# Head-interleaved tile loads, merged head-stacking transfers, and a separate residual copy of x

A Trainium2 kernel in raw Bass, reviewed for correctness before it was run.

## The reference

~~~python
import numpy as np
import jax
import jax.numpy as jnp
def _softmax(x, axis=-1):
    return jax.nn.softmax(x, axis=axis)
def _gelu(x):
    return jax.nn.gelu(x, approximate=True)
def _silu(x):
    return jax.nn.silu(x)
def _sigmoid(x):
    return jax.nn.sigmoid(x)
def _layernorm(x, axis=-1, eps=1e-05):
    m = jnp.mean(x, axis=axis, keepdims=True)
    v = jnp.var(x, axis=axis, keepdims=True)
    return (x - m) / jnp.sqrt(v + eps)
def _scatter_add(tgt, idx, src, axis=0):
    return tgt.at[idx].add(src)
def _segment_sum(src, seg, n):
    return jax.ops.segment_sum(src, seg, n)
kernel_name = 'mk_xattn_ffn_d1_seqx_r4_92d52c'
def setup_inputs(seed: int=0):
    np.random.seed(seed)
    _w = jnp.asarray
    def _rec_inputs():
        import jax
        import jax.numpy as jnp
        _rk = jax.random.key(seed)
        x = 7.22e-05 + 1 * jax.random.normal(jax.random.fold_in(_rk, 1), (16, 256, 512), jnp.float32)
        _lenS = 256 - jax.random.randint(jax.random.fold_in(_rk, 7), (16,), 0, max(1, 256 // 4) + 1, jnp.int32)
        _lenS2 = 256 - jax.random.randint(jax.random.fold_in(_rk, 8), (16,), 0, max(1, 256 // 4) + 1, jnp.int32)
        _ctx_2048P = jax.random.normal(jax.random.fold_in(_rk, 11), (16, 16, 512), jnp.float32)
        _ctx_2048c = jax.random.dirichlet(jax.random.fold_in(_rk, 511), 0.3 * jnp.ones((16,), jnp.float32), (16, 256))
        _ctx_2048t = jnp.einsum('bsk,bkd->bsd', _ctx_2048c, _ctx_2048P)
        _ctx_2048t = _ctx_2048t * jax.lax.rsqrt(jnp.mean(jnp.square(_ctx_2048t)) + 1e-12) * 0.953939
        ctx_2048 = 4.13588e-05 + 0.999923 * (_ctx_2048t + 0.3 * jax.random.normal(jax.random.fold_in(_rk, 611), (16, 256, 512), jnp.float32))
        return (x, ctx_2048)
    x, ctx_2048 = _rec_inputs()
    def _L0_xattn_setup():
        import jax, jax.numpy as jnp
        import numpy as np
        N_HEAD = 8
        key = jax.random.key(seed)
        k1, k2, k3 = jax.random.split(key, 3)
        b, d, m = (4, 256, 512)
        c, n = (256, 512)
        q = jax.random.normal(k1, (b, d, m), dtype=jnp.float32)
        k = jax.random.normal(k2, (d // d * b, d, n), dtype=jnp.float32).reshape(b, d, n)
        v = jax.random.normal(k3, (b, c, n), dtype=jnp.float32)
        return {'q': q, 'k': k, 'v': v}
    _L0_xattn_all = _L0_xattn_setup()
    _L0_xattn_in = {k: v for k, v in _L0_xattn_all.items() if k in ()}
    del _L0_xattn_all
    def _L0_ffn_setup():
        import jax, jax.numpy as jnp
        import numpy as np
        D_MODEL = 512
        D_FF = 2048
        def _act_quant(x):
            scale = 127.0 / jnp.clip(jnp.max(jnp.abs(x), axis=-1, keepdims=True), 1e-05)
            xq = jnp.clip(jnp.round(x * scale), -128.0, 127.0) / scale
            return x + jax.lax.stop_gradient(xq - x)
        def _weight_quant(w):
            scale = 1.0 / jnp.clip(jnp.mean(jnp.abs(w)), 1e-05)
            wq = jnp.clip(jnp.round(w * scale), -1.0, 1.0) / scale
            return w + jax.lax.stop_gradient(wq - w)
        def _bitlinear(x, w):
            return jnp.einsum('bsd,fd->bsf', _act_quant(x), _weight_quant(w))
        key = jax.random.key(seed)
        k_x, k_w1, k_w2 = jax.random.split(key, 3)
        x = jax.random.normal(k_x, (4, 1024, D_MODEL), dtype=jnp.float32)
        W1 = jax.random.normal(k_w1, (D_FF, D_MODEL), dtype=jnp.float32) / np.sqrt(D_MODEL)
        W2 = jax.random.normal(k_w2, (D_MODEL, D_FF), dtype=jnp.float32) / np.sqrt(D_FF)
        return {'x': x, 'W1': W1, 'W2': W2}
    _L0_ffn_all = _L0_ffn_setup()
    _L0_ffn_in = {k: v for k, v in _L0_ffn_all.items() if k in ('W1', 'W2')}
    del _L0_ffn_all
    return {'x': x, 'ctx_2048': ctx_2048, 'L0_ffn_W1': _L0_ffn_in['W1'], 'L0_ffn_W2': _L0_ffn_in['W2']}
def reference(x, ctx_2048, L0_ffn_W1, L0_ffn_W2):
    import jax
    import jax.numpy as jnp
    def _L0_xattn_ref(q, k, v):
        import jax, jax.numpy as jnp
        import numpy as np
        N_HEAD = 8
        b, d, m = q.shape
        c = v.shape[1]
        h = N_HEAD
        qh = q.reshape(b * h, d // h, m)
        kh = k.reshape(b * h, d // h, -1)
        vh = v.reshape(b * h, c // h, -1)
        scale = 1.0 / jnp.sqrt(jnp.asarray(d // h, dtype=q.dtype))
        qk = jnp.einsum('bdm,bdn->bmn', qh, kh) * scale
        sm = jax.nn.softmax(qk, axis=-1)
        ret = jnp.einsum('bmn,bcn->bcm', sm, vh)
        return ret.reshape(b, c, m)
    def _L0_ffn_ref(x, W1, W2):
        import jax, jax.numpy as jnp
        import numpy as np
        D_MODEL = 512
        D_FF = 2048
        def _act_quant(x):
            scale = 127.0 / jnp.clip(jnp.max(jnp.abs(x), axis=-1, keepdims=True), 1e-05)
            xq = jnp.clip(jnp.round(x * scale), -128.0, 127.0) / scale
            return x + jax.lax.stop_gradient(xq - x)
        def _weight_quant(w):
            scale = 1.0 / jnp.clip(jnp.mean(jnp.abs(w)), 1e-05)
            wq = jnp.clip(jnp.round(w * scale), -1.0, 1.0) / scale
            return w + jax.lax.stop_gradient(wq - w)
        def _bitlinear(x, w):
            return jnp.einsum('bsd,fd->bsf', _act_quant(x), _weight_quant(w))
        h = jax.nn.silu(_bitlinear(x, W1))
        return _bitlinear(h, W2)
    x = x + _L0_xattn_ref(_layernorm(x, axis=-1), ctx_2048, ctx_2048)
    x = x + _L0_ffn_ref(_layernorm(x, axis=-1), L0_ffn_W1, L0_ffn_W2)
    return x
_drawn_inputs = setup_inputs
def setup_inputs(seed=0):
    import zlib
    import numpy as np
    out = dict(_drawn_inputs(seed))
    spreads = {}
    factors = {}
    for name, (base, spread) in spreads.items():
        noise = np.random.default_rng([zlib.crc32(name.encode()), seed]).standard_normal(out[name].shape)
        drawn = base * np.exp(spread * noise) if base else spread * noise
        out[name] = jnp.asarray(drawn.astype(out[name].dtype))
    for name, factor in factors.items():
        out[name] = (out[name] * factor).astype(out[name].dtype)
    return out
~~~

## The kernel before

This version passed the check below.

~~~python
import concourse.bass as bass
from concourse import mybir
from contextlib import ExitStack
B, S, D = 16, 256, 512
HEADS = 8
DH = S // HEADS
F = 2048
P = 128
TILES = B * S // P
TH = P // DH
NC = D // P
UNITS = NC * TH
FC = F // D
FG = F // P
RING = 4
STACK = 16 * 3 * TH
EPS = 1e-5
MAGIC = 12582912.0
LEVELS = 127.0
SCALE = DH ** -0.5
class Slot:
    def __init__(self, i, b, looped):
        self.i, self.b, self.looped = i, b, looped
    def has(self, off):
        return self.looped or 0 <= RING * self.i + self.b + off < TILES
    def at(self, per_tile, off, more):
        return self.i * (RING * per_tile) + (per_tile * (self.b + off) + more)
    def lap(self, off, each):
        return self.i * each + each * ((self.b + off) // RING + 1)
    def ring(self, off):
        return (self.b + off) % RING
def wait(engine, sem, slot, per_tile, off, more):
    value = slot.at(per_tile, off, more)
    if slot.looped or value > 0:
        engine.wait_ge(sem, value)
def wait_alone(engine, sem, slot, per_tile, off, more, passed):
    wait(engine, sem, slot, per_tile, off, more)
    if slot.looped:
        engine.sem_inc(passed, 1)
def build(nc, x, ctx_in, w1, w2, out):
    f32 = mybir.dt.float32
    f16 = mybir.dt.float16
    ALU = mybir.AluOpType
    ACT = mybir.ActivationFunctionType
    AX = mybir.AxisListType
    x_t = x.rearrange("b (t p) d -> (b t) p d", p=P)
    c_t = ctx_in.rearrange("b (t p) d -> (b t) p d", p=P)
    o_t = out.rearrange("b (t p) d -> (b t) p d", p=P)
    w1_v = w1.rearrange("(g p) d -> p g d", p=P)
    w2_v = w2.rearrange("(g p) f -> p g f", p=P)
    stack = ExitStack()
    with stack:
        def sb(name, shape, dt):
            return stack.enter_context(nc.sbuf_tensor(name, shape, dt))
        def pb(name, shape, dt):
            return stack.enter_context(nc.psum_tensor(name, shape, dt))
        def sem(name):
            return stack.enter_context(nc.semaphore(name))
        xs = sb("xs", [P, RING, D], f32)
        cs = sb("cs", [P, RING, D], f32)
        xn = sb("xn", [P, 2, D], f32)
        qh = sb("qh", [P, 2, D], f16)
        ql = sb("ql", [P, 2, D], f16)
        kh = sb("kh", [P, 2, D], f16)
        kl = sb("kl", [P, 2, D], f16)
        ks = sb("ks", [P, RING, TH, D], f16)
        qs = sb("qs", [P, RING, TH, D], f16)
        vt = sb("vt", [P, 2, NC, P], f32)
        probs = sb("probs", [P, 2, TH, D], f32)
        pvs = sb("pvs", [P, 2, D], f32)
        dns = sb("dns", [P, 2, D], f32)
        rden = sb("rden", [P, D], f32)
        att = sb("att", [P, 2, D], f32)
        x1 = sb("x1", [P, RING, D], f32)
        xn2 = sb("xn2", [P, D], f32)
        xqm = sb("xqm", [P, D], f32)
        xqt = sb("xqt", [P, NC, P], f16)
        th = sb("th", [P, 2, D], f32)
        hu = sb("hu", [P, F], f32)
        hqt = sb("hqt", [P, FG, P], f16)
        ys = sb("ys", [P, 2, D], f32)
        wraw = sb("wraw", [P, F * D // P], f32)
        w1t = sb("w1t", [P, NC, F], f16)
        w2t = sb("w2t", [P, FG, D], f16)
        mx = sb("mx", [P, RING, UNITS], f32)
        cparts = sb("cparts", [P, RING, 2, UNITS], f16)
        crow = sb("crow", [2 * UNITS, 2, P], f16)
        bn1 = sb("bn1", [P, RING, 6], f32)
        mv1 = sb("mv1", [P, RING, 2], f32)
        sm1 = sb("sm1", [P, RING, 8], f32)
        bn2 = sb("bn2", [P, RING, 6], f32)
        mv2 = sb("mv2", [P, RING, 2], f32)
        sm2 = sb("sm2", [P, RING, 8], f32)
        hmx = sb("hmx", [P, RING, FC], f32)
        sm3 = sb("sm3", [P, RING, 8], f32)
        wst = sb("wst", [P, 2, 12], f32)
        half = sb("half", [P, 1], f32)
        ones = sb("ones", [P, DH], f32)
        idf = sb("idf", [P, P], f32)
        idh = sb("idh", [P, P], f16)
        NEGMU, VEPS, RSTD, GABS, GALL, GC, INVG, ESC = range(8)
        AM, AMC, RQ, SQ, HZ = range(3, 8)
        HMAX, HS, HR, QS, FO = range(5)
        st = [pb(f"st{k}", [P, D], f32) for k in range(2)]
        mxp = [pb(f"mxp{k}", [P, D], f32) for k in range(2)]
        pv = pb("pv", [P, D], f32)
        dn = pb("dn", [P, D], f32)
        bank_a = pb("bank_a", [P, D], f32)
        bank_b = pb("bank_b", [P, D], f32)
        x_loaded = [sem(f"x_loaded{r}") for r in range(RING)]
        c_loaded = [sem(f"c_loaded{r}") for r in range(RING)]
        k_stacked = [sem(f"k_stacked{r}") for r in range(RING)]
        q_stacked = [sem(f"q_stacked{r}") for r in range(RING)]
        c_stacked = [sem(f"c_stacked{r}") for r in range(RING)]
        y_stored = [sem(f"y_stored{r}") for r in range(2)]
        consts = sem("consts")
        consts0 = sem("consts0")
        passed = sem("passed")
        ln1 = sem("ln1")
        LN1 = 9
        ln1p = sem("ln1p")
        kh_done = sem("kh_done")
        qh_done = sem("qh_done")
        mx_done = sem("mx_done")
        max_done = sem("max_done")
        cpart_done = sem("cpart_done")
        ct_done = sem("ct_done")
        ct_evac = sem("ct_evac")
        vt_done = sem("vt_done")
        vt_evac = sem("vt_evac")
        st_done = sem("st_done")
        exp_done = sem("exp_done")
        pv_done = sem("pv_done")
        pv_evac = sem("pv_evac")
        ln2 = sem("ln2")
        LN2 = 14
        ln2p = sem("ln2p")
        xqt_done = sem("xqt_done")
        xqt_evac = sem("xqt_evac")
        f1_done = sem("f1_done")
        tanh_done = sem("tanh_done")
        gate_done = sem("gate_done")
        hmax = sem("hmax")
        HM = 9
        hq_done = sem("hq_done")
        ht_done = sem("ht_done")
        ht_evac = sem("ht_evac")
        f2_done = sem("f2_done")
        y_done = sem("y_done")
        w_loaded = [sem(f"w_loaded{k}") for k in range(2)]
        w_abs = sem("w_abs")
        w_step = sem("w_step")
        WS = 7
        w_sum = sem("w_sum")
        w_t = sem("w_t")
        w_evac = sem("w_evac")
        block = stack.enter_context(nc.Block())
        @block.sync
        def _(sp):
            def load(slot, off):
                r = slot.ring(off)
                wait_alone(sp, ln2p, slot, 4, off - RING, 1, passed)
                t = slot.at(1, off, 0)
                sp.dma_start(xs[:, r, :], x_t[t, :, :]).then_inc(x_loaded[r], 16)
                sp.dma_start(cs[:, r, :], c_t[t, :, :]).then_inc(c_loaded[r], 16)
            def run(slot, loads=True):
                if slot.has(2):
                    r, k = slot.ring(2), slot.ring(2) % 2
                    wait_alone(sp, st_done, slot, UNITS, 2 - RING, UNITS, passed)
                    wait(sp, ln1, slot, LN1, 2, 9)
                    for g, part in enumerate((kh, kl, kh)):
                        for h in range(TH):
                            sp.dma_start(ks[DH * g:DH * (g + 1), r, h, :], part[DH * h:DH * (h + 1), k, :]).then_inc(k_stacked[r], 16)
                    wait(sp, ln1p, slot, 4, 2, 4)
                    for g, part in enumerate((qh, qh, ql)):
                        for h in range(TH):
                            sp.dma_start(qs[DH * g:DH * (g + 1), r, h, :], part[DH * h:DH * (h + 1), k, :]).then_inc(q_stacked[r], 16)
                if slot.has(3) and loads:
                    load(slot, 3)
                if slot.has(1):
                    r, k = slot.ring(1), slot.ring(1) % 2
                    wait(sp, ct_evac, slot, 1, 1, 1)
                    for part in range(2):
                        sp.dma_start(qs[3 * DH + part:3 * DH + part + 1, r, :, :].rearrange("o h (c m) -> o (h c) m", m=P),
                                     crow[UNITS * part:UNITS * (part + 1), k, :]).then_inc(c_stacked[r], 16)
                if slot.has(-2):
                    wait_alone(sp, y_done, slot, 1, -2, 1, passed)
                    sp.dma_start(o_t[slot.at(1, -2, 0), :, :], ys[:, slot.ring(-2) % 2, :]).then_inc(y_stored[slot.ring(-2) % 2], 16)
            for r in range(2):
                sp.sem_inc(y_stored[r], 16)
            first = Slot(0, -3, False)
            load(first, 3)
            load(first, 4)
            sp.dma_start(wraw[:, :].rearrange("p (g d) -> p g d", d=D), w1_v).then_inc(w_loaded[0], 16)
            run(Slot(0, -2, False), loads=False)
            run(Slot(0, -1, False))
            sp.wait_ge(w_t, 16)
            sp.dma_start(wraw[:, :].rearrange("p (g f) -> p g f", f=F), w2_v).then_inc(w_loaded[1], 16)
            run(Slot(0, 0, False))
            run(Slot(0, 1, False))
            LOOPS = 6
            with sp.Fori(0, LOOPS) as i:
                for b in range(2, 2 + RING):
                    run(Slot(i, b, True))
            for s in range(2 + LOOPS * RING, TILES + 2):
                run(Slot(LOOPS, s - LOOPS * RING, False))
            for r in range(2):
                sp.wait_ge(y_stored[r], 16 * (TILES // 2 + 1))
        @block.gpsimd
        def _(pool):
            pool.memset(idf[:, :], 0.0).then_inc(consts0, 1)
            pool.memset(idh[:, :], 0.0).then_inc(consts0, 1)
            pool.memset(ones[:, :], 1.0).then_inc(consts, 1)
            pool.memset(half[:, :], -0.5).then_inc(consts, 1)
            pool.wait_ge(consts0, 2)
            for m in (idf, idh):
                pool.affine_select(out=m[:, :], in_=m[:, :], compare_op=ALU.not_equal, fill=1.0,
                                   base=0, pattern=[[-1, P]], channel_multiplier=1).then_inc(consts, 1)
            pool.wait_ge(consts, 4)
            pool.memset(ks[3 * DH:P, :, :, :], -1.0).then_inc(consts, 1)
            pool.wait_ge(consts, 5)
            def run(slot):
                if slot.has(2):
                    r, k = slot.ring(2), slot.ring(2) % 2
                    sm = sm1[:, r, :]
                    wait_alone(pool, ln1, slot, LN1, 2, 2, passed)
                    pool.partition_all_reduce(sm[:, GALL:GALL + 1], sm[:, GABS:GABS + 1], P, REDUCE_MAX).then_inc(ln1p, 1)
                    wait(pool, ln1, slot, LN1, 2, 5)
                    pool.tensor_tensor(sm[:, RSTD:RSTD + 1], sm[:, VEPS:VEPS + 1], half[:, :], ALU.pow).then_inc(ln1p, 1)
                    wait(pool, ln1p, slot, 4, 2, 2)
                    wait_alone(pool, qh_done, slot, 1, 0, 1, passed)
                    pool.tensor_scalar(xn[:, k, :], xs[:, r, :], sm[:, NEGMU:NEGMU + 1], sm[:, RSTD:RSTD + 1],
                                       ALU.add, ALU.mult).then_inc(ln1p, 1)
                if slot.has(-2):
                    r = slot.ring(-2)
                    wait_alone(pool, hmax, slot, HM, -2, 8, passed)
                    for g in range(FC):
                        pool.tensor_scalar(hu[:, g * D:(g + 1) * D], hu[:, g * D:(g + 1) * D], sm3[:, r, QS:QS + 1], MAGIC,
                                           ALU.mult, ALU.add).then_inc(hq_done, 1)
                if slot.has(2):
                    r, k = slot.ring(2), slot.ring(2) % 2
                    wait(pool, qh_done, slot, 1, 2, 1)
                    if slot.looped or slot.has(0):
                        pool.wait_ge(q_stacked[slot.ring(0)], slot.lap(0, STACK))
                    pool.tensor_tensor(ql[:, k, :], xn[:, k, :], qh[:, k, :], ALU.subtract).then_inc(ln1p, 1)
                if slot.has(-1):
                    r = slot.ring(-1)
                    sm = sm2[:, r, :]
                    wait(pool, ln2, slot, LN2, -1, 5)
                    pool.tensor_tensor(x1[:, r, :], att[:, r % 2, :], xs[:, r, :], ALU.add).then_inc(ln2p, 1)
                    wait(pool, ln2, slot, LN2, -1, 9)
                    pool.tensor_tensor(sm[:, RSTD:RSTD + 1], sm[:, VEPS:VEPS + 1], half[:, :], ALU.pow).then_inc(ln2p, 1)
                    wait_alone(pool, ln2p, slot, 4, -1, 2, passed)
                    pool.tensor_scalar(xn2[:, :], x1[:, r, :], sm[:, NEGMU:NEGMU + 1], sm[:, RSTD:RSTD + 1],
                                       ALU.add, ALU.mult).then_inc(ln2p, 1)
                    wait(pool, ln2, slot, LN2, -1, 13)
                    wait_alone(pool, xqt_done, slot, 1, -2, 1, passed)
                    pool.tensor_scalar(xqm[:, :], xn2[:, :], sm[:, SQ:SQ + 1], MAGIC, ALU.mult, ALU.add).then_inc(ln2p, 1)
            run(Slot(0, -2, False))
            run(Slot(0, -1, False))
            for k in range(2):
                pool.wait_ge(w_step, WS * k + 1)
                pool.partition_all_reduce(wst[:, k, 5:6], wst[:, k, 4:5], P, REDUCE_ADD).then_inc(w_sum, 1)
            run(Slot(0, 0, False))
            run(Slot(0, 1, False))
            with pool.Fori(0, 7) as i:
                for b in range(2, 2 + RING):
                    run(Slot(i, b, True))
            for s in range(30, TILES + 2):
                run(Slot(7, s - 28, False))
        @block.scalar
        def _(act):
            def exp(slot, u):
                c, h = divmod(u, TH)
                r = slot.ring(0)
                if u == 0:
                    wait(act, ln1, slot, LN1, 0, 8)
                if h == 0:
                    wait(act, pv_done, slot, NC, 0, c - 1)
                wait(act, st_done, slot, UNITS, 0, u + 1)
                act.activation(probs[:, c % 2, h, :], st[u % 2][:, :], ACT.Exp, scale=sm1[:, r, ESC:ESC + 1]).then_inc(exp_done, 1)
            def run(slot):
                for u in range(UNITS):
                    if slot.has(0):
                        exp(slot, u)
                    if slot.has(-1) and u == 2:
                        k = slot.ring(-1) % 2
                        wait(act, pv_done, slot, NC, -1, NC)
                        act.copy(pvs[:, k, :], pv[:, :]).then_inc(pv_evac, 1)
                        act.copy(dns[:, k, :], dn[:, :]).then_inc(pv_evac, 1)
                    if slot.has(2) and u == 3:
                        r, k = slot.ring(2), slot.ring(2) % 2
                        if slot.has(0):
                            act.wait_ge(k_stacked[slot.ring(0)], slot.lap(0, STACK))
                        wait(act, ln1, slot, LN1, 2, 7)
                        act.activation(kh[:, k, :], cs[:, r, :], ACT.Copy, scale=sm1[:, r, INVG:INVG + 1]).then_inc(kh_done, 1)
                    if slot.has(2) and u == 4:
                        k = slot.ring(2) % 2
                        if slot.has(0):
                            act.wait_ge(q_stacked[slot.ring(0)], slot.lap(0, STACK))
                        wait(act, ln1p, slot, 4, 2, 3)
                        act.copy(qh[:, k, :], xn[:, k, :]).then_inc(qh_done, 1)
                    if slot.has(-2) and 3 <= u < 3 + FC:
                        g = u - 3
                        wait(act, ht_done, slot, FC, -2, g + 1)
                        act.activation(hqt[:, NC * g:NC * (g + 1), :], bank_a[:, :].rearrange("p (c t) -> p c t", t=P),
                                       ACT.Copy, bias=-MAGIC).then_inc(ht_evac, 1)
                    if slot.has(1) and u == 7:
                        k = slot.ring(1) % 2
                        wait(act, vt_done, slot, 1, 1, 1)
                        wait(act, pv_done, slot, NC, -1, NC)
                        act.copy(vt[:, k, :, :], bank_a[:, :].rearrange("p (c t) -> p c t", t=P)).then_inc(vt_evac, 1)
                    if slot.has(1) and u == 9:
                        k = slot.ring(1) % 2
                        wait(act, ct_done, slot, 1, 1, 1)
                        if slot.has(-1):
                            act.wait_ge(c_stacked[slot.ring(-1)], slot.lap(-1, 32))
                        act.copy(crow[:, k, :], bank_a[0:2 * UNITS, 0:P // 2].bitcast(f16)).then_inc(ct_evac, 1)
                    if slot.has(-1) and u == 10:
                        wait(act, xqt_done, slot, 1, -1, 1)
                        act.activation(xqt[:, :, :], bank_a[:, :].rearrange("p (c t) -> p c t", t=P),
                                       ACT.Copy, bias=-MAGIC).then_inc(xqt_evac, 1)
                    if slot.has(-1) and 11 <= u < 11 + FC:
                        fc = u - 11
                        bank = (bank_b, bank_a)[fc % 2]
                        wait(act, f1_done, slot, FC, -1, fc + 1)
                        wait(act, gate_done, slot, FC, -1, fc - 1)
                        if fc == 0:
                            wait(act, ln2, slot, LN2, -1, 14)
                        act.activation(th[:, fc % 2, :], bank[:, :], ACT.Tanh,
                                       scale=sm2[:, slot.ring(-1), HZ:HZ + 1]).then_inc(tanh_done, 1)
            run(Slot(0, -2, False))
            run(Slot(0, -1, False))
            for k in range(2):
                act.wait_ge(w_loaded[k], 16)
                for q in range(4):
                    if q + 4 * k:
                        act.wait_ge(w_abs, q + 4 * k)
                    act.activation(hu[:, :], wraw[:, q * F:(q + 1) * F], ACT.Abs,
                                   accum_out=wst[:, k, q:q + 1]).then_inc(w_abs, 1)
                for g in range(16):
                    bank = (bank_a, bank_b)[g % 2]
                    act.wait_ge(w_t, 16 * k + g + 1)
                    dst = w1t[:, :, g * P:(g + 1) * P] if k == 0 else w2t[:, g, :].rearrange("p (c t) -> p c t", t=P)
                    act.activation(dst, bank[:, :].rearrange("p (c t) -> p c t", t=P), ACT.Copy, bias=-MAGIC).then_inc(w_evac, 1)
            run(Slot(0, 0, False))
            run(Slot(0, 1, False))
            with act.Fori(0, 7) as i:
                for b in range(2, 2 + RING):
                    run(Slot(i, b, True))
            for s in range(30, TILES + 2):
                run(Slot(7, s - 28, False))
        @block.vector
        def _(dve):
            def prepare(slot):
                r = slot.ring(2)
                sm = sm1[:, r, :]
                dve.wait_ge(x_loaded[r], slot.lap(2, 16))
                dve.bn_stats(bn1[:, r, :], xs[:, r, :]).then_inc(ln1, 1)
                dve.wait_ge(c_loaded[r], slot.lap(2, 16))
                dve.tensor_reduce(out=sm[:, GABS:GABS + 1], in_=cs[:, r, :], axis=AX.X, op=ALU.max,
                                  apply_absolute_value=True).then_inc(ln1, 1)
                wait_alone(dve, ln1, slot, LN1, 2, 1, passed)
                dve.bn_aggr(mv1[:, r, :], bn1[:, r, :]).then_inc(ln1, 1)
                wait(dve, ln1, slot, LN1, 2, 3)
                dve.tensor_scalar(sm[:, NEGMU:NEGMU + 1], mv1[:, r, 0:1], -1.0, None, ALU.mult).then_inc(ln1, 1)
                dve.tensor_scalar(sm[:, VEPS:VEPS + 1], mv1[:, r, 1:2], EPS, None, ALU.add).then_inc(ln1, 1)
            def key_scale(slot):
                r = slot.ring(2)
                sm = sm1[:, r, :]
                wait(dve, ln1p, slot, 4, 2, 1)
                dve.tensor_scalar(sm[:, GC:GC + 1], sm[:, GALL:GALL + 1], 1e-30, None, ALU.max).then_inc(ln1, 1)
                wait(dve, ln1, slot, LN1, 2, 6)
                dve.reciprocal(sm[:, INVG:INVG + 1], sm[:, GC:GC + 1]).then_inc(ln1, 1)
                dve.tensor_scalar(sm[:, ESC:ESC + 1], sm[:, GC:GC + 1], SCALE, None, ALU.mult).then_inc(ln1, 1)
            def key_low(slot):
                r, k = slot.ring(2), slot.ring(2) % 2
                wait(dve, kh_done, slot, 1, 2, 1)
                dve.scalar_tensor_tensor(out=kl[:, k, :], in0=cs[:, r, :], scalar=sm1[:, r, INVG:INVG + 1],
                                         in1=kh[:, k, :], op0=ALU.mult, op1=ALU.subtract).then_inc(ln1, 1)
            def maximum(slot, u):
                off, m = (1, u + 8) if u < 8 else (2, u - 8)
                if not slot.has(off):
                    return
                wait(dve, mx_done, slot, UNITS, off, m + 1)
                c, h = divmod(m, TH)
                dve.reduce_max(mx[:, slot.ring(off), NC * h + c:NC * h + c + 1], mxp[u % 2][:, :], axis=AX.X).then_inc(max_done, 1)
            def maximum_parts(slot):
                r = slot.ring(1)
                wait(dve, max_done, slot, UNITS, 1, UNITS)
                dve.tensor_copy(cparts[:, r, 0, :], mx[:, r, :]).then_inc(cpart_done, 1)
                wait(dve, cpart_done, slot, 2, 1, 1)
                dve.tensor_tensor(cparts[:, r, 1, :], mx[:, r, :], cparts[:, r, 0, :], ALU.subtract).then_inc(cpart_done, 1)
            def invert(slot, q):
                k = slot.ring(-1) % 2
                w = slice(q * P, (q + 1) * P)
                wait(dve, pv_evac, slot, 2, -1, 2)
                dve.reciprocal(rden[:, w], dns[:, k, w]).then_inc(ln2, 1)
            def attend(slot):
                k = slot.ring(-1) % 2
                wait(dve, ln2, slot, LN2, -1, 4)
                dve.tensor_tensor(att[:, k, :], pvs[:, k, :], rden[:, :], ALU.mult).then_inc(ln2, 1)
            def norm2(slot):
                r = slot.ring(-1)
                sm = sm2[:, r, :]
                wait(dve, ln2p, slot, 4, -1, 1)
                dve.bn_stats(bn2[:, r, :], x1[:, r, :]).then_inc(ln2, 1)
                wait_alone(dve, ln2, slot, LN2, -1, 6, passed)
                dve.bn_aggr(mv2[:, r, :], bn2[:, r, :]).then_inc(ln2, 1)
                wait(dve, ln2, slot, LN2, -1, 7)
                dve.tensor_scalar(sm[:, NEGMU:NEGMU + 1], mv2[:, r, 0:1], -1.0, None, ALU.mult).then_inc(ln2, 1)
                dve.tensor_scalar(sm[:, VEPS:VEPS + 1], mv2[:, r, 1:2], EPS, None, ALU.add).then_inc(ln2, 1)
            def scale2(slot):
                r = slot.ring(-1)
                sm = sm2[:, r, :]
                wait(dve, ln2p, slot, 4, -1, 3)
                dve.tensor_reduce(out=sm[:, AM:AM + 1], in_=xn2[:, :], axis=AX.X, op=ALU.max,
                                  apply_absolute_value=True).then_inc(ln2, 1)
                wait(dve, ln2, slot, LN2, -1, 10)
                dve.tensor_scalar(sm[:, AMC:AMC + 1], sm[:, AM:AM + 1], 1e-5, None, ALU.max).then_inc(ln2, 1)
                wait(dve, ln2, slot, LN2, -1, 11)
                dve.reciprocal(sm[:, RQ:RQ + 1], sm[:, AMC:AMC + 1]).then_inc(ln2, 1)
                wait(dve, ln2, slot, LN2, -1, 12)
                dve.tensor_scalar(sm[:, SQ:SQ + 1], sm[:, RQ:RQ + 1], LEVELS, None, ALU.mult).then_inc(ln2, 1)
                dve.tensor_scalar(sm[:, HZ:HZ + 1], sm[:, AMC:AMC + 1], wst[:, 0, 8:9], None, ALU.mult).then_inc(ln2, 1)
            def gate(slot, fc):
                r = slot.ring(-1)
                bank = (bank_b, bank_a)[fc % 2]
                w = slice(fc * D, (fc + 1) * D)
                wait(dve, tanh_done, slot, FC, -1, fc + 1)
                wait(dve, ht_done, slot, FC, -2, fc + 1)
                dve.scalar_tensor_tensor(out=hu[:, w], in0=th[:, fc % 2, :], scalar=1.0, in1=bank[:, :],
                                         op0=ALU.add, op1=ALU.mult).then_inc(gate_done, 1)
            def hidden_max(slot, fc):
                wait(dve, gate_done, slot, FC, -1, fc + 1)
                dve.tensor_reduce(out=hmx[:, slot.ring(-1), fc:fc + 1], in_=hu[:, fc * D:(fc + 1) * D], axis=AX.X, op=ALU.max,
                                  apply_absolute_value=True).then_inc(hmax, 1)
            def hidden_scale(slot, off):
                r = slot.ring(off)
                sm = sm3[:, r, :]
                hz = sm2[:, r, HZ:HZ + 1]
                wait(dve, hmax, slot, HM, off, 4)
                dve.tensor_reduce(out=sm[:, HMAX:HMAX + 1], in_=hmx[:, r, :], axis=AX.X, op=ALU.max).then_inc(hmax, 1)
                wait(dve, hmax, slot, HM, off, 5)
                dve.tensor_scalar(sm[:, HS:HS + 1], sm[:, HMAX:HMAX + 1], hz, 1e-5, ALU.mult, ALU.max).then_inc(hmax, 1)
                wait(dve, hmax, slot, HM, off, 6)
                dve.reciprocal(sm[:, HR:HR + 1], sm[:, HS:HS + 1]).then_inc(hmax, 1)
                wait(dve, hmax, slot, HM, off, 7)
                dve.tensor_scalar(sm[:, QS:QS + 1], sm[:, HR:HR + 1], LEVELS, hz, ALU.mult, ALU.mult).then_inc(hmax, 1)
                dve.tensor_scalar(sm[:, FO:FO + 1], sm[:, HS:HS + 1], wst[:, 1, 8:9], None, ALU.mult).then_inc(hmax, 1)
            def finish(slot):
                r, k = slot.ring(-2), slot.ring(-2) % 2
                wait(dve, f2_done, slot, FC, -2, FC)
                wait(dve, hmax, slot, HM, -2, 9)
                dve.wait_ge(y_stored[k], slot.i * 32 + 16 * ((slot.b - 2) // 2 + 1))
                dve.scalar_tensor_tensor(out=ys[:, k, :], in0=bank_b[:, :], scalar=sm3[:, r, FO:FO + 1],
                                         in1=x1[:, r, :], op0=ALU.mult, op1=ALU.add).then_inc(y_done, 1)
            def run(slot):
                for u in range(UNITS):
                    maximum(slot, u)
                    if u == 0 and slot.has(-2):
                        hidden_scale(slot, -2)
                    if u == 0 and slot.has(2):
                        prepare(slot)
                    if u == 1 and slot.has(2):
                        key_scale(slot)
                    if u in (3, 4) and slot.has(-1):
                        invert(slot, 2 * (u - 3))
                        invert(slot, 2 * (u - 3) + 1)
                    if u == 4 and slot.has(2):
                        key_low(slot)
                    if u == 5 and slot.has(-1):
                        attend(slot)
                    if u == 7 and slot.has(-1):
                        norm2(slot)
                    if u == 8 and slot.has(1):
                        maximum_parts(slot)
                    if u == 8 and slot.has(-2):
                        finish(slot)
                    if u == 9 and slot.has(-1):
                        scale2(slot)
                    if 12 <= u < 12 + FC and slot.has(-1):
                        gate(slot, u - 12)
                        hidden_max(slot, u - 12)
            run(Slot(0, -2, False))
            run(Slot(0, -1, False))
            for k in range(2):
                n = [WS * k]
                def step(ins):
                    n[0] += 1
                    ins.then_inc(w_step, 1)
                dve.wait_ge(w_abs, 4 * (k + 1))
                w = wst[:, k, :]
                step(dve.tensor_reduce(out=w[:, 4:5], in_=w[:, 0:4], axis=AX.X, op=ALU.add))
                dve.wait_ge(w_sum, k + 1)
                step(dve.tensor_scalar(w[:, 6:7], w[:, 5:6], 1.0 / (F * D), 1e-5, ALU.mult, ALU.max))
                dve.wait_ge(w_step, n[0])
                step(dve.reciprocal(w[:, 7:8], w[:, 6:7]))
                step(dve.tensor_scalar(w[:, 8:9], w[:, 6:7], (0.5 if k == 0 else 1.0) / LEVELS, None, ALU.mult))
                dve.wait_ge(w_step, n[0])
                step(dve.tensor_scalar(wraw[:, :], wraw[:, :], w[:, 7:8], 1.0, ALU.mult, ALU.min))
                dve.wait_ge(w_step, n[0])
                step(dve.tensor_scalar(wraw[:, :], wraw[:, :], -1.0, MAGIC, ALU.max, ALU.add))
                dve.memset(w[:, 9:10], 0.0).then_inc(w_step, 1)
            run(Slot(0, 0, False))
            run(Slot(0, 1, False))
            with dve.Fori(0, 7) as i:
                for b in range(2, 2 + RING):
                    run(Slot(i, b, True))
            for s in range(30, TILES + 2):
                run(Slot(7, s - 28, False))
        @block.tensor
        def _(pe):
            pe.wait_ge(consts, 5)
            def scores(slot, u):
                c, h = divmod(u, TH)
                r = slot.ring(0)
                if u == 0:
                    pe.wait_ge(c_stacked[r], slot.lap(0, 32))
                wait(pe, exp_done, slot, UNITS, 0, u - 1)
                pe.matmul(st[u % 2][:, :], ks[0:3 * DH + 2, r, h, c * P:(c + 1) * P], qs[0:3 * DH + 2, r, h, :],
                          start=True, stop=True).then_inc(st_done, 1)
            def maxima(slot, u):
                off, m = (1, u + 8) if u < 8 else (2, u - 8)
                if not slot.has(off):
                    return
                c, h = divmod(m, TH)
                r = slot.ring(off)
                if m == 0:
                    pe.wait_ge(k_stacked[r], slot.lap(off, STACK))
                    pe.wait_ge(q_stacked[r], slot.lap(off, STACK))
                wait(pe, max_done, slot, UNITS, off, m - 1)
                pe.matmul(mxp[u % 2][:, :], qs[0:3 * DH, r, h, c * P:(c + 1) * P], ks[0:3 * DH, r, h, :],
                          start=True, stop=True).then_inc(mx_done, 1)
            def values(slot, off, c):
                k = slot.ring(off) % 2
                wait(pe, exp_done, slot, UNITS, off, TH * (c + 1))
                if c == 0:
                    wait(pe, vt_evac, slot, 1, off, 1)
                    wait(pe, pv_evac, slot, 2, off, 0)
                for h in range(TH):
                    pe.matmul(pv[DH * h:DH * (h + 1), :], vt[:, k, c, DH * h:DH * (h + 1)], probs[:, c % 2, h, :],
                              start=(c == 0), stop=(c == NC - 1), skip_group_check=True)
                for h in range(TH):
                    last = pe.matmul(dn[DH * h:DH * (h + 1), :], ones[:, :], probs[:, c % 2, h, :],
                                     start=(c == 0), stop=(c == NC - 1), skip_group_check=True)
                last.then_inc(pv_done, 1)
            def hidden_transpose(slot, g):
                wait(pe, hq_done, slot, FC, -2, g + 1)
                if g == 0:
                    wait(pe, gate_done, slot, FC, -2, FC)
                else:
                    wait(pe, ht_evac, slot, FC, -2, g)
                for j in range(NC):
                    last = pe.transpose(bank_a[:, j * P:(j + 1) * P], hu[:, (NC * g + j) * P:(NC * g + j + 1) * P], idf[:, :])
                last.then_inc(ht_done, 1)
            def second(slot, g):
                wait(pe, ht_evac, slot, FC, -2, g + 1)
                for j in range(NC):
                    f = NC * g + j
                    last = pe.matmul(bank_b[:, :], hqt[:, f, :], w2t[:, f, :], start=(f == 0), stop=(f == FG - 1))
                last.then_inc(f2_done, 1)
            def values_transpose(slot):
                r = slot.ring(1)
                pe.wait_ge(c_loaded[r], slot.lap(1, 16))
                if slot.has(-2):
                    wait(pe, ht_evac, slot, FC, -2, FC)
                elif slot.has(0):
                    wait(pe, ct_evac, slot, 1, 0, 1)
                if slot.has(-1) and not slot.has(-2):
                    wait(pe, xqt_evac, slot, 1, -2, 1)
                for j in range(NC):
                    last = pe.transpose(bank_a[:, j * P:(j + 1) * P], cs[:, r, j * P:(j + 1) * P], idf[:, :])
                last.then_inc(vt_done, 1)
            def maxima_transpose(slot):
                wait(pe, cpart_done, slot, 2, 1, 2)
                wait(pe, vt_evac, slot, 1, 1, 1)
                pe.transpose(bank_a[0:2 * UNITS, 0:P // 2].bitcast(f16), cparts[:, slot.ring(1), :, :].rearrange("p a b -> p (a b)"),
                             idh[:, :]).then_inc(ct_done, 1)
            def tokens_transpose(slot):
                wait(pe, ln2p, slot, 4, -1, 4)
                if slot.has(1):
                    wait(pe, ct_evac, slot, 1, 1, 1)
                elif slot.has(-2):
                    wait(pe, ht_evac, slot, FC, -2, FC)
                for j in range(NC):
                    last = pe.transpose(bank_a[:, j * P:(j + 1) * P], xqm[:, j * P:(j + 1) * P], idf[:, :])
                last.then_inc(xqt_done, 1)
            def first(slot, fc):
                bank = (bank_b, bank_a)[fc % 2]
                if fc == 0:
                    wait(pe, xqt_evac, slot, 1, -1, 1)
                    if slot.has(-2):
                        wait(pe, y_done, slot, 1, -2, 1)
                if fc >= 2:
                    wait(pe, gate_done, slot, FC, -1, fc - 1)
                for j in range(NC):
                    last = pe.matmul(bank[:, :], xqt[:, j, :], w1t[:, j, fc * D:(fc + 1) * D], start=(j == 0), stop=(j == NC - 1))
                last.then_inc(f1_done, 1)
            def run(slot):
                for u in range(UNITS):
                    if slot.has(0):
                        scores(slot, u)
                    maxima(slot, u)
                    if u == 1 and slot.has(-1):
                        values(slot, -1, NC - 1)
                    if u in (5, 9, 13) and slot.has(0):
                        values(slot, 0, (u - 5) // 4)
                    if slot.has(-2):
                        if 3 <= u < 3 + FC:
                            hidden_transpose(slot, u - 3)
                        if 4 <= u < 4 + FC:
                            second(slot, u - 4)
                    if u == 7 and slot.has(1):
                        values_transpose(slot)
                    if u == 9 and slot.has(1):
                        maxima_transpose(slot)
                    if slot.has(-1):
                        if u == 10:
                            tokens_transpose(slot)
                        if 11 <= u < 11 + FC:
                            first(slot, u - 11)
            run(Slot(0, -2, False))
            run(Slot(0, -1, False))
            for k in range(2):
                pe.wait_ge(w_step, WS * k + 6)
                for g in range(16):
                    n = 16 * k + g
                    bank = (bank_a, bank_b)[g % 2]
                    if n >= 2:
                        pe.wait_ge(w_evac, n - 1)
                    for j in range(NC):
                        src = wraw[:, g * D + j * P:g * D + (j + 1) * P] if k == 0 else wraw[:, j * F + g * P:j * F + (g + 1) * P]
                        last = pe.transpose(bank[:, j * P:(j + 1) * P], src, idf[:, :])
                    last.then_inc(w_t, 1)
            pe.wait_ge(w_evac, 32)
            run(Slot(0, 0, False))
            run(Slot(0, 1, False))
            with pe.Fori(0, 7) as i:
                for b in range(2, 2 + RING):
                    run(Slot(i, b, True))
            for s in range(30, TILES + 2):
                run(Slot(7, s - 28, False))
import concourse.bass_isa as _isa
REDUCE_MAX, REDUCE_ADD = _isa.ReduceOp.max, _isa.ReduceOp.add
def kernel(x, ctx_2048, L0_ffn_W1, L0_ffn_W2):
    import numpy as np
    import concourse.bacc as bacc
    from concourse.bass_utils import run_bass_kernel_spmd
    nc = bacc.Bacc("TRN2", target_bir_lowering=False, num_devices=1)
    arrays, args = {}, []
    for name, a in (("x", x), ("ctx", ctx_2048), ("w1", L0_ffn_W1), ("w2", L0_ffn_W2)):
        arrays[name] = np.ascontiguousarray(a)
        args.append(nc.dram_tensor(name, a.shape, mybir.dt.from_np(arrays[name].dtype), kind="ExternalInput").ap())
    args.append(nc.dram_tensor("out", x.shape, mybir.dt.float32, kind="ExternalOutput").ap())
    build(nc, *args)
    return run_bass_kernel_spmd(nc, [arrays], core_ids=[0]).results[0]["out"]
~~~

## The change

The change cuts the number of small transfers on the sync queue. Tiles of x and the context are loaded with partition index j*TH+h, so that one copy of a whole [128, 512] tile lands as [32, 4, 512] in the stacked operands, in place of one copy per head. The two correction rows also go out in one transfer. The residual add needs rows in their natural order, so x is loaded a second time into a two-slot buffer `xr`, and the `xs`/`cs` ring slots are released earlier, on `vt_evac`.

~~~diff
--- before.py
+++ after.py
@@ -12,13 +12,15 @@
 UNITS = NC * TH
 FC = F // D
 FG = F // P
 RING = 4
-STACK = 16 * 3 * TH
+STACK = 16 * 3
 EPS = 1e-5
 MAGIC = 12582912.0
 LEVELS = 127.0
 SCALE = DH ** -0.5
+REDUCE_MAX = bass.bass_isa.ReduceOp.max
+REDUCE_ADD = bass.bass_isa.ReduceOp.add
 class Slot:
     def __init__(self, i, b, looped):
         self.i, self.b, self.looped = i, b, looped
     def has(self, off):
@@ -43,9 +45,10 @@
     ALU = mybir.AluOpType
     ACT = mybir.ActivationFunctionType
     AX = mybir.AxisListType
     x_t = x.rearrange("b (t p) d -> (b t) p d", p=P)
-    c_t = ctx_in.rearrange("b (t p) d -> (b t) p d", p=P)
+    xi_t = x.rearrange("b (t h j) d -> (b t) j h d", h=TH, j=DH)
+    ci_t = ctx_in.rearrange("b (t h j) d -> (b t) j h d", h=TH, j=DH)
     o_t = out.rearrange("b (t p) d -> (b t) p d", p=P)
     w1_v = w1.rearrange("(g p) d -> p g d", p=P)
     w2_v = w2.rearrange("(g p) f -> p g f", p=P)
     stack = ExitStack()
@@ -56,8 +59,9 @@
             return stack.enter_context(nc.psum_tensor(name, shape, dt))
         def sem(name):
             return stack.enter_context(nc.semaphore(name))
         xs = sb("xs", [P, RING, D], f32)
+        xr = sb("xr", [P, 2, D], f32)
         cs = sb("cs", [P, RING, D], f32)
         xn = sb("xn", [P, 2, D], f32)
         qh = sb("qh", [P, 2, D], f16)
         ql = sb("ql", [P, 2, D], f16)
@@ -108,8 +112,9 @@
         bank_a = pb("bank_a", [P, D], f32)
         bank_b = pb("bank_b", [P, D], f32)
         x_loaded = [sem(f"x_loaded{r}") for r in range(RING)]
         c_loaded = [sem(f"c_loaded{r}") for r in range(RING)]
+        xr_loaded = [sem(f"xr_loaded{r}") for r in range(2)]
         k_stacked = [sem(f"k_stacked{r}") for r in range(RING)]
         q_stacked = [sem(f"q_stacked{r}") for r in range(RING)]
         c_stacked = [sem(f"c_stacked{r}") for r in range(RING)]
         y_stored = [sem(f"y_stored{r}") for r in range(2)]
@@ -158,32 +163,32 @@
         @block.sync
         def _(sp):
             def load(slot, off):
                 r = slot.ring(off)
-                wait_alone(sp, ln2p, slot, 4, off - RING, 1, passed)
+                wait_alone(sp, vt_evac, slot, 1, off - RING, 1, passed)
                 t = slot.at(1, off, 0)
-                sp.dma_start(xs[:, r, :], x_t[t, :, :]).then_inc(x_loaded[r], 16)
-                sp.dma_start(cs[:, r, :], c_t[t, :, :]).then_inc(c_loaded[r], 16)
+                sp.dma_start(xs[:, r, :], xi_t[t, :, :, :]).then_inc(x_loaded[r], 16)
+                sp.dma_start(cs[:, r, :], ci_t[t, :, :, :]).then_inc(c_loaded[r], 16)
             def run(slot, loads=True):
                 if slot.has(2):
                     r, k = slot.ring(2), slot.ring(2) % 2
                     wait_alone(sp, st_done, slot, UNITS, 2 - RING, UNITS, passed)
                     wait(sp, ln1, slot, LN1, 2, 9)
                     for g, part in enumerate((kh, kl, kh)):
-                        for h in range(TH):
-                            sp.dma_start(ks[DH * g:DH * (g + 1), r, h, :], part[DH * h:DH * (h + 1), k, :]).then_inc(k_stacked[r], 16)
+                        sp.dma_start(ks[DH * g:DH * (g + 1), r, :, :], part[:, k, :]).then_inc(k_stacked[r], 16)
                     wait(sp, ln1p, slot, 4, 2, 4)
                     for g, part in enumerate((qh, qh, ql)):
-                        for h in range(TH):
-                            sp.dma_start(qs[DH * g:DH * (g + 1), r, h, :], part[DH * h:DH * (h + 1), k, :]).then_inc(q_stacked[r], 16)
+                        sp.dma_start(qs[DH * g:DH * (g + 1), r, :, :], part[:, k, :]).then_inc(q_stacked[r], 16)
                 if slot.has(3) and loads:
                     load(slot, 3)
+                if slot.has(0):
+                    k = slot.ring(0) % 2
+                    wait_alone(sp, ln2p, slot, 4, -2, 1, passed)
+                    sp.dma_start(xr[:, k, :], x_t[slot.at(1, 0, 0), :, :]).then_inc(xr_loaded[k], 16)
                 if slot.has(1):
                     r, k = slot.ring(1), slot.ring(1) % 2
                     wait(sp, ct_evac, slot, 1, 1, 1)
-                    for part in range(2):
-                        sp.dma_start(qs[3 * DH + part:3 * DH + part + 1, r, :, :].rearrange("o h (c m) -> o (h c) m", m=P),
-                                     crow[UNITS * part:UNITS * (part + 1), k, :]).then_inc(c_stacked[r], 16)
+                    sp.dma_start(qs[3 * DH:3 * DH + 2, r, :, :].rearrange("o h m -> o (h m)"), crow[:, k, :]).then_inc(c_stacked[r], 16)
                 if slot.has(-2):
                     wait_alone(sp, y_done, slot, 1, -2, 1, passed)
                     sp.dma_start(o_t[slot.at(1, -2, 0), :, :], ys[:, slot.ring(-2) % 2, :]).then_inc(y_stored[slot.ring(-2) % 2], 16)
             for r in range(2):
@@ -246,9 +251,10 @@
                 if slot.has(-1):
                     r = slot.ring(-1)
                     sm = sm2[:, r, :]
                     wait(pool, ln2, slot, LN2, -1, 5)
-                    pool.tensor_tensor(x1[:, r, :], att[:, r % 2, :], xs[:, r, :], ALU.add).then_inc(ln2p, 1)
+                    pool.wait_ge(xr_loaded[r % 2], slot.i * 32 + 16 * ((slot.b - 1) // 2 + 1))
+                    pool.tensor_tensor(x1[:, r, :], att[:, r % 2, :], xr[:, r % 2, :], ALU.add).then_inc(ln2p, 1)
                     wait(pool, ln2, slot, LN2, -1, 9)
                     pool.tensor_tensor(sm[:, RSTD:RSTD + 1], sm[:, VEPS:VEPS + 1], half[:, :], ALU.pow).then_inc(ln2p, 1)
                     wait_alone(pool, ln2p, slot, 4, -1, 2, passed)
                     pool.tensor_scalar(xn2[:, :], x1[:, r, :], sm[:, NEGMU:NEGMU + 1], sm[:, RSTD:RSTD + 1],
@@ -313,9 +319,9 @@
                     if slot.has(1) and u == 9:
                         k = slot.ring(1) % 2
                         wait(act, ct_done, slot, 1, 1, 1)
                         if slot.has(-1):
-                            act.wait_ge(c_stacked[slot.ring(-1)], slot.lap(-1, 32))
+                            act.wait_ge(c_stacked[slot.ring(-1)], slot.lap(-1, 16))
                         act.copy(crow[:, k, :], bank_a[0:2 * UNITS, 0:P // 2].bitcast(f16)).then_inc(ct_evac, 1)
                     if slot.has(-1) and u == 10:
                         wait(act, xqt_done, slot, 1, -1, 1)
                         act.activation(xqt[:, :, :], bank_a[:, :].rearrange("p (c t) -> p c t", t=P),
@@ -515,9 +521,9 @@
             def scores(slot, u):
                 c, h = divmod(u, TH)
                 r = slot.ring(0)
                 if u == 0:
-                    pe.wait_ge(c_stacked[r], slot.lap(0, 32))
+                    pe.wait_ge(c_stacked[r], slot.lap(0, 16))
                 wait(pe, exp_done, slot, UNITS, 0, u - 1)
                 pe.matmul(st[u % 2][:, :], ks[0:3 * DH + 2, r, h, c * P:(c + 1) * P], qs[0:3 * DH + 2, r, h, :],
                           start=True, stop=True).then_inc(st_done, 1)
             def maxima(slot, u):
@@ -538,9 +544,9 @@
                 if c == 0:
                     wait(pe, vt_evac, slot, 1, off, 1)
                     wait(pe, pv_evac, slot, 2, off, 0)
                 for h in range(TH):
-                    pe.matmul(pv[DH * h:DH * (h + 1), :], vt[:, k, c, DH * h:DH * (h + 1)], probs[:, c % 2, h, :],
+                    pe.matmul(pv[DH * h:DH * (h + 1), :], vt[:, k, c, h:P:TH], probs[:, c % 2, h, :],
                               start=(c == 0), stop=(c == NC - 1), skip_group_check=True)
                 for h in range(TH):
                     last = pe.matmul(dn[DH * h:DH * (h + 1), :], ones[:, :], probs[:, c % 2, h, :],
                                      start=(c == 0), stop=(c == NC - 1), skip_group_check=True)
@@ -640,10 +646,8 @@
                 for b in range(2, 2 + RING):
                     run(Slot(i, b, True))
             for s in range(30, TILES + 2):
                 run(Slot(7, s - 28, False))
-import concourse.bass_isa as _isa
-REDUCE_MAX, REDUCE_ADD = _isa.ReduceOp.max, _isa.ReduceOp.add
 def kernel(x, ctx_2048, L0_ffn_W1, L0_ffn_W2):
     import numpy as np
     import concourse.bacc as bacc
     from concourse.bass_utils import run_bass_kernel_spmd
~~~

## The check

The check is the build for the chip, then a run in the instruction-level simulator with its race detector on. The run must end, and the outputs must be finite and agree with the reference within bounds. The ways it can end:

A. it passes
B. a data race: two accesses to the same memory (SBUF, PSUM or DRAM) that nothing orders, a PSUM bank conflict among them
C. a semaphore race: a wait that different increments can meet, or an increment or clear that is not ordered with a wait and can change what the wait sees
D. deadlock or hang: instructions wait on each other for ever, whether the build finds the cycle, the simulator stops, or the run times out
E. NaN or inf turns up in an output or on the way
F. wrong values: finite, but they differ from the reference by more than the check allows
G. a read of memory that was never written or still holds another tile's data, or an access out of bounds
H. the build refuses the kernel: no space, an operand or instruction that the hardware rules do not allow, or a check of the builder such as low-precision accumulation
I. the chip stops the program with an error

## The review, before the run

**Layout.** `xi_t` and `ci_t` give [32, 4, 512] per tile, so partition p = 4j+h holds row 32h+j. LayerNorm statistics are per row. `GALL` is reduced over all partitions, so both are indifferent to the order.

The copy `ks[DH*g:DH*(g+1), r, :, :] <- part[:, k, :]` walks p = 4j+h into (j, h), which matches the old per-head result. `crow` partition 16·part+4h+c goes to flat offset (4h+c)·128 in row `3*DH+part`, also as before.

`vt[:, k, c, h:P:TH]` selects columns h+4j, 32 of them for every h (for h=3: 3..127). `pv` rows are therefore 32h+j, natural order. `att`, `x1` and the output stay natural, and `xr` is loaded through `x_t`, also natural.

**`xs`/`cs` reuse.** At slot s, `load(slot, 3)` overwrites tile s-1 after `vt_evac` ≥ s, so the PE transposes of `cs` are finished. The other readers are the DVE reductions, `kh`, `key_low` and Pool's `xn`. Sync covered these in slot s-3 with `wait(sp, ln1, slot, LN1, 2, 9)` and `wait(sp, ln1p, slot, 4, 2, 4)`. The residual add no longer reads `xs`.

**Edges lost with the old `ln2p` wait.** `key_scale` rewrites `ESC` for tile s+3 in DVE slot s+1. DVE had already waited in slot s for `pv_evac` of tile s-1, which implies all its exps. The `sm1` reuse therefore does not depend on the removed edge.

**`xr`.** The load of tile s into slot s%2 waits `ln2p` ≥ 4(s-2)+1, the add of tile s-2. Slots 0 and 1 give negative values and skip the wait. Pool waits 32i+16((b-1)//2+1); for tile T = 4i+b-1 that equals 16(T//2+1). At s=1 it is 16, and at s=32 (i=7, b=4) it is 256, the sixteenth load of that parity. Only one load per semaphore is in flight.

**Other counts.** Three copies of 16 give STACK=48, used by every `k_stacked` and `q_stacked` wait. `c_stacked` gets one increment of 16, and both waits were changed to 16. A later lap's increments follow the earlier waits: PE through `st_done`, and ACT and Pool through `ln1`/`ln1p`.

**Progress.** Sync slot s waits on Pool slot s-1, which needs `xr_loaded` from sync slot s-2. The `vt_evac` wait refers to ACT slot s-2. No cycle appears, including at slots -2..1 around the weight phase.

**Dynamic waits.** The new register-addressed load uses `wait_alone`, as the existing ones do. Two consecutive dynamic waits before Pool's `tensor_tensor` already occur at the `ql` write.

**Space.** `xr` adds 4 KiB. The total is about 202,400 bytes per partition, below the roughly 208 KiB the Trainium skill's SBUF page leaves usable. PSUM is still eight banks.

**Numerics.** The same products are formed in the same dtypes. The fp32 stationary operand is now strided by four, which is an ordinary free-dimension step.

**Least trusted place.** The DMAs now have different shapes on the two sides: [128,512] against [32,4,512], and [2,2048] against [32,128]. If the builder demanded equal shapes it would refuse. If it split the SBUF partition dimension to match, a later dimension would step whole partitions, which the skill's DMA page says mis-addresses.

Three things weigh against that fault. The old [1,16,128] from [16,128] copy already had unequal shapes. The DMA page chooses the engine count from each side's own slowest dimension. The written SBUF patterns step partitions only in dim 0. The load is also blocked on the DRAM side, as that page advises. Smaller builder risks are the stepped slice and the `bass.bass_isa` attribute.

Chances: A 0.73, B 0.05, C 0.02, D 0.03, E 0.01, F 0.05, G 0.02, H 0.08, I 0.01.

Forecast: A

## The result

The version passed the check.

## Which parts matter

Each of these was run through the same check:

- the change without its part at lines 172 to 185 (from `for h in range(TH):`) of the kernel before: failed with a semaphore race ("SemaphoreRace: PE (I-3081) waits for semaphore $110 k_stacked0 >= 48, which can be met by SP (I-60) (incremented it to 16), SP (I-61) (incremented it to 32), SP (I-62) (incremented it to 48) and also by SP (I-63) (incremented it to 64), SP (I-64) (incremented it to 80), SP (I-65) (incremented it to 96): on hardware the wait may pass after either.")
- the change without its part at lines 250 to 317 (from `pool.tensor_tensor(x1[:, r, :], att[:, r % 2, :], xs[:, r, :], ALU.add`) of the kernel before: failed with a data race ("RaceCondition: Single-core race (core 0) / WRITE(xs) without proper synchronization with prior op READ(xs) which is Pool instruction #39, but this WRITE is only synchronized with Pool instructions through #38. The current op is SDMA packets on HWDGE queue of SP (qSPDynamicHW) engines 0,1,2,3,4,5,6,7,8,9,10,11,12,13,14,15 (#37 on engine 0). / Prior Instruction I-437 :  PL TensorTensor wait:S[ln2]>=5 out=[dt.float32@x1_set:[[2048, 128], [1, 512]]] in=[dt.float32@att_set:[[1024, 128], [1, 512]], dt.float32@xs_set:[[2048, 128], [1, 512]]] op=AluOpType.add  u")

## Why

Three things decide the pass. The early release of the `xs` and `cs` slots was paired with moving the residual read elsewhere, every count followed the merged transfers, and the new row order was followed through `vt` and the residual. The runs with a part left out bear on the first two.

**Slot reuse.** `wait_alone(sp, vt_evac, slot, 1, off - RING, 1, passed)` makes sync slot s load tile s+3 once `vt_evac` reaches s. By then the context transposes of tile s-1, which held the same ring slot, are done. The other early readers of tile s-1 were covered in sync slot s-3: `wait(sp, ln1, slot, LN1, 2, 9)` follows `key_low`, and `wait(sp, ln1p, slot, 4, 2, 4)` follows the `ql` write.

The residual add of tile s-1 is not covered. It runs in Pool slot s, while `vt_evac` for that tile comes from ACT slot s-2. Restoring `xs[:, r, :]` in the add gave a data race: the write of `xs` was ordered with Pool only "through #38", and the read was #39. This fits the code. Sync slot s waits for the `ql` write of tile s+2, and the add is the next Pool operation after it.

That run also dropped Pool's `xr_loaded` wait and restored the ACT wait `slot.lap(-1, 32)`. Against one increment of 16 per lap the ACT wait would ask for more than arrives in time, but the race was reported first. Its own effect was not run. Even with a later release, `xs` would give the add rows in interleaved order, so values would be wrong (not run).

**The second copy of x.** Sync loads tile s into `xr[:, k, :]` after `wait_alone(sp, ln2p, slot, 4, -2, 1, passed)`, that is, `ln2p` ≥ 4(s-2)+1, the add of tile s-2. Pool waits `slot.i * 32 + 16 * ((slot.b - 1) // 2 + 1)`, which is 16(T//2+1) for tile T. Two loads per parity per four-slot trip give the 32. The `ln2p` wait states directly that the add of tile s-2 is done before its rows are overwritten. Earlier sync waits also follow that add: the `ql` write of tile s+2 while that tile exists, and in slot s-1 the `y_done` of tile s-3, which DVE raises after `norm2` has waited for the add. Leaving the `ln2p` wait out was not run.

**Counts.** Three copies of 16 make the 48 of `STACK = 16 * 3`. With lines 172 to 185 of the old sync code left in place, twelve copies of 16 ran against waits for 48. The check reported that `k_stacked0 >= 48` could be met by increments to 16, 32, 48 and also by those to 64, 80, 96. That run also lacked the `xr` load and kept two `c_stacked` transfers per tile. A Pool wait with no producer would follow, but the semaphore race came first.

**Layout.** Partition 4j+h holds row 32h+j. `part[:, k, :]` walked in order into `[32, 4, 512]` gives head h its row j. `vt[:, k, c, h:P:TH]` picks columns 4j+h, so `pv` row 32h+j is in natural order, and `xr` is loaded through `x_t` in natural order too. Keeping `DH * h:DH * (h + 1)` in `vt` would mix rows of all heads and give wrong values (not run).

**What is not settled.** Both partial runs left out several lines at once. Neither isolates the `vt` step, the `ln2p` wait on `xr`, or the `c_stacked` counts. Those rest on the trace above and on the full version passing.

## On a chip

The pass shows that the build and the simulator accept DMAs whose two sides are shaped differently, such as `[128, 512]` into `[32, 4, 512]`; no chip run is shown. The Trainium skill's DMA page says an SBUF pattern that steps partitions outside dim 0 builds and runs but mis-addresses on trn2. The written patterns avoid that, yet what the DMA lowers to is not shown.

## The review in hindsight

The forecast was right. The step that decided it was the reader list for the early release, ending with "The residual add no longer reads `xs`". The run that put that read back raced on exactly that buffer. The count "Three copies of 16 give STACK=48" is likewise matched by the run in which twelve copies raced against a wait for 48.

The place trusted least, the unequal shapes of the two DMA sides, was judged unlikely to fail in the review, on the old `crow` transfer, the DMA page's engine count and dim 0 carrying the partitions, but it was left open in the chances. The pass agrees for the build and the simulator. No real flaw in the reasoning shows.

## What to carry to other kernels

When a buffer is released on an earlier semaphore, list every reader of the old contents and find the wait that covers each; a reader later than the new release needs its own copy or its own wait. When several DMAs are merged, recompute increments per lap and change every wait on that semaphore with them: in the run above surplus increments were reported as a semaphore race, since on hardware the wait may pass before the intended transfers are done. When rows are permuted at load, follow the permutation to each place that uses partition order, including stepped slices of transposed data and residual adds.
